# A change to a kernel

A Trainium2 kernel in Tile for eight cores. Each change is traced through the code before it is run; then its result is given, and at the end why.

## The inputs

From the reference program:

~~~python
kernel_name = 'mk_adj_preln_d1_adj_r2_a31870'
_drawn_inputs = setup_float32
def setup_float32(seed: int=0):
    np.random.seed(seed)
    _w = jnp.asarray
    def _rec_inputs():
        import jax
        import jax.numpy as jnp
        _gk = jax.random.key(0)
        x = -0.001547 + 1.001 * jax.random.normal(jax.random.fold_in(_gk, 1), (1354, 64), jnp.float32)
        _w = (1.0 + jnp.arange(1354, dtype=jnp.float32)) ** (-0.5)
        _w = _w / _w.mean()
        _pij = jnp.clip(0.0118168 * _w[:, None] * _w[None, :], 0.0, 1.0)
        _a = jax.random.uniform(jax.random.fold_in(_gk, 2), (1354, 1354)) < _pij
        _a = jnp.logical_or(_a, jnp.eye(1354, dtype=bool))
        _af = _a.astype(jnp.float32)
        _af = _af * jax.random.uniform(jax.random.fold_in(_gk, 3), (1354, 1354), jnp.float32, 0.05, 1)
        adj = _af
        return (x, adj)
    x, adj = _rec_inputs()
    def _L0_gnn_setup():
        import jax, jax.numpy as jnp
        import numpy as np
        def _laplacian(A):
            d = jnp.sum(A, axis=-1)
            dinv = 1.0 / jnp.sqrt(d)
            return A * dinv[:, None] * dinv[None, :]
        def _poly(A, theta):
            t = jax.nn.sigmoid(theta)
            N = A.shape[-1]
            P = jnp.eye(N, dtype=A.dtype)
            seg = P
            for i in range(theta.shape[0]):
                seg = seg @ A
                P = P + seg * t[i]
            return P
        key = jax.random.key(0)
        k1, k2, k3, k4 = jax.random.split(key, 4)
        N, DIN, DOUT, K_CHEB = (2048, 64, 64, 2)
        return {'x': jax.random.normal(k1, (N, DIN), dtype=jnp.float32), 'A': jax.random.uniform(k2, (N, N), dtype=jnp.float32), 'theta': jax.random.normal(k3, (K_CHEB,), dtype=jnp.float32), 'W': jax.random.normal(k4, (DOUT, DIN), dtype=jnp.float32) / np.float32(np.sqrt(DIN)), 'b': jnp.zeros((DOUT,), dtype=jnp.float32), 'k': 4}
    _L0_gnn_all = _L0_gnn_setup()
    _L0_gnn_in = {k: v for k, v in _L0_gnn_all.items() if k in ('theta', 'W', 'b')}
    del _L0_gnn_all
    return {'x': x, 'adj': adj, 'L0_gnn_theta': _L0_gnn_in['theta'], 'L0_gnn_W': _L0_gnn_in['W'], 'L0_gnn_b': _L0_gnn_in['b']}
def setup_float32(seed=0):
    import zlib
    import numpy as np
    out = dict(_drawn_inputs(seed))
    spreads = {'L0_gnn_b': (0.0, 0.1)}
    factors = {'L0_gnn_theta': 64.0}
    for name, (base, spread) in spreads.items():
        noise = np.random.default_rng([zlib.crc32(name.encode()), seed]).standard_normal(out[name].shape)
        drawn = base * np.exp(spread * noise) if base else spread * noise
        out[name] = jnp.asarray(drawn.astype(out[name].dtype))
    for name, factor in factors.items():
        out[name] = (out[name] * factor).astype(out[name].dtype)
    return out
def setup_inputs():
    return {k: jnp.asarray(v).astype(jnp.bfloat16) for k, v in setup_float32(0).items()}
~~~

## The kernel

This version passes the check below.

~~~python
import numpy as np
import ml_dtypes
import concourse.bass as bass
from concourse import mybir
F32 = mybir.dt.float32
BF = mybir.dt.bfloat16
AL = mybir.AluOpType
AF = mybir.ActivationFunctionType
AX = mybir.AxisListType
N = 1354
NT = 11
B2 = 1018
KP = [128] * 8 + [112] * 3
BC = [512, 512, 330]
ZO = [0, 512, 768, 1024, 1226]
ZW = [512, 256, 256, 202, 128]
NEG = -(1.0 - 2.0 ** -22)
SWD = [256, 256, 224]
def input_shard_spec():
    return {}
def kernel(tc, ins, outs):
    nc = tc.nc
    x, A, theta, W, b = (ins[k] for k in ("x", "adj", "L0_gnn_theta", "L0_gnn_W", "L0_gnn_b"))
    out = outs[0]
    bf = ml_dtypes.bfloat16
    e2 = np.zeros((42, 98 + 336), np.float32)
    for i in range(42):
        e2[i, 98 + 112 * (i // 14) + i % 14] = 1.0
    e2_tab = nc.inline_tensor(e2.astype(bf), name="e2_tab")
    with tc.sbuf_pool(name="sb", bufs=1) as sb, tc.psum_pool(name="ps", bufs=1) as ps, tc.manual_schedule():
        def T(shape, dt, name):
            return sb.tile(shape, dt, name=name)
        def bank(name, tag, dt=F32):
            return ps.tile([128, 512 if dt == F32 else 1024], dt, name=name, tag=tag)
        Ac1 = T([128, N], BF, "Ac1")
        T2f = T([128, N], BF, "T2f")
        At = [T([128, NT, BC[i]], BF, f"At{i}") for i in range(3)]
        IB = T([128, 128], BF, "IB")
        E2 = T([106, 224], BF, "E2")
        SW = T([106, 106], F32, "SW")
        th = T([128, 2], BF, "th")
        t = T([128, 2], F32, "t")
        bb = T([128, 64], BF, "bb")
        Wn = T([64, 64], BF, "Wn")
        xo = T([128, 2, 64], BF, "xo")
        zl = T([128, 128], BF, "zl")
        on = T([128, 128], BF, "on")
        zr = T([128, 512], BF, "zr")
        KD = T([128, NT], F32, "KD")
        V2 = T([128, NT], BF, "V2")
        Q2 = T([128, 3, 2], BF, "Q2")
        QA = T([128, 8, 2], BF, "QA")
        qb2 = T([106, 736], F32, "qb2")
        g = T([128, NT, 64], BF, "g")
        YG1 = T([128, 8, 64], BF, "YG1")
        YG2 = T([112, 3, 64], BF, "YG2")
        own_d = T([128, 2], F32, "own_d")
        d1h = T([128, 3], F32, "d1h")
        eps = T([128, 1], F32, "eps")
        d2s = T([106, 1], F32, "d2s")
        dum = T([128, 1], F32, "dum")
        ee = T([128, 2], F32, "ee")
        nth = T([128, 2], F32, "nth")
        jnk = T([128, N], BF, "jnk")
        jnk2 = T([42, N], BF, "jnk2")
        qb = T([128, N], F32, "qb")
        Z1 = T([128, N + 32], F32, "Z1")
        Z2 = T([106, 736], F32, "Z2")
        def own1(src, c0, c1, i):
            return src[0:1024, c0:c1].rearrange("(p c) d -> p c d", c=8)[:, bass.ds(i, 1), :].rearrange(
                "p c d -> p (c d)")
        def own2(src, c0, c1, i):
            v = src[B2:N, c0:c1].rearrange("(t c p) d -> t c p d", t=3, c=8)
            return v[:, bass.ds(i, 1), :, :].rearrange("t c p d -> t (c p) d")
        def ktile(ap, s):
            if s < 8:
                return ap[:, 0:1024].rearrange("p (a c) -> p c a", c=8)[:, s, :]
            return ap[:, B2 + 112 * (s - 8):B2 + 112 * (s - 7)]
        hist = []
        def dma(depth, out_, in_, eng=None):
            i = (eng or nc.sync).dma_start(out=out_, in_=in_)
            if depth and len(hist) >= depth:
                tc.add_manual_dep(i.ins, hist[-depth].ins.name, mybir.DependencyInfo(
                    mybir.DependencyClass.Sync, mybir.DependencyReason.DATA), reason="pace loads")
            hist.append(i)
        def after(op):
            tc.add_manual_dep(hist[-1].ins, op.ins.name, mybir.DependencyInfo(
                mybir.DependencyClass.Sync, mybir.DependencyReason.DATA), reason="pace loads")
        def load(depth, s0, s1, i, eng=None):
            p = KP[s0]
            c0, c1 = 512 * i, 512 * i + BC[i]
            if s0 < 8:
                src = A[0:1024, c0:c1].rearrange("(a c) d -> a c d", c=8)[:, s0:s1, :]
            else:
                r = B2 + 112 * (s0 - 8)
                src = A[r:r + 112 * (s1 - s0), c0:c1].rearrange("(s a) d -> a s d", a=112)
            dma(depth, At[i][0:p, s0:s1, :], src, eng)
        nc.vector.memset(T2f[32:64, :], 0.0)
        nc.vector.memset(d2s[:], 0.0)
        nc.vector.memset(own_d[:], 1.0)
        nc.gpsimd.memset(zl[:], 0.0)
        nc.gpsimd.memset(zr[:], 0.0)
        nc.gpsimd.dma_start(out=th[:], in_=theta[:].unsqueeze(0).broadcast_to([128, 2]))
        nc.gpsimd.memset(IB[:], 0.0)
        nc.gpsimd.affine_select(out=IB[:], in_=IB[:], compare_op=AL.not_equal, fill=1.0, base=0,
                                pattern=[[-1, 128]], channel_multiplier=1)
        nc.gpsimd.memset(ee[:], float(np.e))
        nc.gpsimd.memset(KD[:, 8:NT], 1.0)
        nc.gpsimd.memset(eps[:], 1e-5)
        nc.gpsimd.memset(dum[:], 1.0)
        nc.vector.memset(Z2[:], 0.0)
        nc.vector.memset(qb2[:], 0.0)
        nc.vector.memset(SW[:], 0.0)
        nc.vector.memset(E2[:], 0.0)
        pidv = nc.vector.partition_id()
        for arm in tc.SwitchCoreId([mybir.EngineType.SP, mybir.EngineType.Pool], n=512):
            me = arm.logical % 8
            nc.gpsimd.dma_start(out=xo[:, 0, :], in_=own1(x, 0, 64, me))
            nc.gpsimd.dma_start(out=xo[0:42, 1, :], in_=own2(x, 0, 64, me))
            nc.sync.dma_start(out=Ac1[:, 0:1024], in_=own1(A, 0, 1024, me))
            nc.sync.dma_start(out=Ac1[:, 1024:N], in_=own1(A, 1024, N, me))
            nc.sync.dma_start(out=T2f[0:42, :], in_=own2(A, 0, N, me))
            for s in range(4):
                load(0, s, s + 1, 0)
            for o, c0, c1 in ((0, 4, 1024), (1020, 1132, N)):
                nc.sync.dma_start(out=T2f[64:106, o:o + c1 - c0], in_=own2(A, c0, c1, me))
            hist.clear()
        with tc.collective(replica_groups=[list(range(8))], sems=7,
                           shared_outs=[KD[:], V2[:], Q2[:], QA[:], g[:], YG1[:], YG2[:]]) as cc:
            sem = cc.sems
            def gather(i, o1, o2, K1, K2, K):
                i1 = cc.remote_dma_broadcast_einops(K1, o1, remote_sem=sem[i], repeat="R p f -> S p R f")
                i2 = cc.remote_dma_broadcast_einops(K2, o2, remote_sem=sem[i],
                                                    repeat="R (t p) f -> S (R p) t f", sizes={"p": 14})
                cc.wait_inc(sem[i], i1 + i2, acquire=[K[:]])
            nc.gpsimd.tensor_scalar(out=nth[:], in0=th[:], scalar1=-1.0, scalar2=88.0, op0=AL.mult, op1=AL.min)
            nc.gpsimd.tensor_tensor(out=nth[:], in0=ee[:], in1=nth[:], op=AL.pow)
            U1 = [bank(f"U1_{i}", f"u1_{i}") for i in range(2)] + [None, bank("U1_2", "u1_2")]
            U2 = [bank(f"U2_{i}", f"u2_{i}") for i in range(3)]
            for u, w in ((U1[0], 512), (U2[0], 256), (U1[1], 512), (U2[1], 256), (U2[2], 256), (U1[3], 512)):
                nc.tensor.matmul(u[:, 0:w], zl[:], zr[:, 0:w], start=True, stop=True, skip_group_check=True)
            def warm(n, w=512, i=3):
                for _ in range(n):
                    nc.tensor.matmul(U1[i][:, 0:w], zl[:], zr[:, 0:w], start=True, stop=True, skip_group_check=True)
            warm(1, 256)
            nc.scalar.activation(dum[:], dum[:], AF.Abs_reciprocal_sqrt)
            AT = T([128, NT, 170], BF, "AT")
            pA = bank("pA0", "A", BF)
            pB = bank("pB0", "B", BF)
            def rowsum(j, src, acc):
                return nc.vector.tensor_scalar(out=j, in0=src, scalar1=1.0, scalar2=0.0, op0=AL.mult, op1=AL.add,
                                        accum_out=acc)
            stt = T([128, 2, 6], F32, "stt")
            mv = T([128, 2, 2], F32, "mv")
            rs = T([128, 2], F32, "rs")
            hh = T([128, 2, 64], BF, "hh")
            hT = T([128, 256], BF, "hT")
            WT = T([128, 64], BF, "WT")
            go = T([128, 2, 64], BF, "go")
            xb = T([128, 2, 64], F32, "xb")
            PO = [128, 42]
            rdo = T([128, 2], F32, "rdo")
            sd = T([128, 2], F32, "sd")
            al = T([128, 2], F32, "al")
            ga = T([128, 2], F32, "ga")
            rowsum(jnk[:, 0:1024], Ac1[:, 0:1024], d1h[:, 0:1])
            r2 = nc.scalar.activation(jnk[:, 1024:N], Ac1[:, 1024:N], AF.Identity, accum_out=d1h[:, 1:2])
            rowsum(jnk2[:], T2f[0:42, :], own_d[0:42, 1:2])
            od = nc.vector.tensor_add(own_d[:, 0:1], d1h[:, 0:1], d1h[:, 1:2])
            load(0, 4, 5, 0)
            after(od)
            for s in range(5, NT):
                load(6, s, s + 1, 0)
            for s0, s1 in ((0, 1), (1, 2), (2, 3), (3, 4), (4, 5), (5, 6), (6, 7), (7, 8), (8, 10), (10, 11)):
                load(6, s0, s1, 1)
            for s0, s1 in ((0, 2), (2, 4), (4, 6), (6, 8), (8, 10), (10, 11)):
                load(5, s0, s1, 2)
            gather(0, own_d[:, 0:1], own_d[0:42, 1:2], KD[:, 0:8].unsqueeze(2), KD[0:112, 8:NT].unsqueeze(2), KD)
            for s in range(8):
                nc.tensor.transpose(pA[:, s * 128:(s + 1) * 128], ktile(Ac1[:], s), IB[:])
            for s in range(NT):
                nc.tensor.transpose(pB[0:KP[s], s * 42:(s + 1) * 42], ktile(T2f[0:42, :], s), IB[0:42, 0:42])
            pC = bank("pC0", "u1_2", BF)
            for s in range(8, NT):
                nc.tensor.transpose(pC[0:112, (s - 8) * 128:(s - 7) * 128], ktile(Ac1[:], s), IB[:])
            def feat(r):
                p = PO[r]
                nc.vector.bn_stats(out=stt[0:p, r, :], in_=xo[0:p, r, :])
                nc.vector.bn_aggr(out=mv[0:p, r, :], in_=stt[0:p, r, :])
                nc.vector.tensor_scalar(out=hh[0:p, r, :], in0=xo[0:p, r, :], scalar1=mv[0:p, r, 0:1], scalar2=0.0,
                                        op0=AL.subtract, op1=AL.max)
            def pre1(i):
                nc.scalar.activation(U1[i][:, 0:ZW[i]], Ac1[:, ZO[i]:ZO[i] + ZW[i]], AF.Identity, scale=t[:, 0:1])
            def pre2(i):
                if i < 2:
                    nc.scalar.activation(
                        U2[i][0:106, 0:256].rearrange("p (a c) -> p a c", c=4),
                        T2f[0:106, 512 * i:512 * i + 512].rearrange("p (a c) -> p a c", c=8)[:, :, 0:4],
                        AF.Identity, scale=t[0:106, 0:1])
                else:
                    nc.scalar.activation(U2[i][0:106, 0:224], T2f[0:106, B2:1242], AF.Identity, scale=t[0:106, 0:1])
            nc.scalar.copy(AT[:, 0:4, 42:170], pA[:, 0:512].rearrange("p (s c) -> p s c", c=128))
            nc.scalar.copy(AT[:, 4:8, 42:170], pA[:, 512:1024].rearrange("p (s c) -> p s c", c=128))
            nc.vector.tensor_scalar_add(nth[:], nth[:], 1.0)
            nc.vector.reciprocal(t[:], nth[:])
            nc.vector.tensor_copy(AT[:, 0:8, 0:42], pB[:, 0:336].rearrange("p (s c) -> p s c", c=42))
            rd = T([128, NT], F32, "rd")
            V1 = T([128, NT], BF, "V1")
            rdt = T([128, NT], F32, "rdt")
            nc.vector.tensor_copy(AT[0:112, 8:NT, 0:42], pB[0:112, 336:462].rearrange("p (s c) -> p s c", c=42))
            nc.scalar.copy(AT[0:112, 8:NT, 42:170], pC[0:112, 0:384].rearrange("p (s c) -> p s c", c=128))
            nc.scalar.activation(V1[:], KD[:], AF.Abs_reciprocal_sqrt)
            nc.vector.reciprocal(rd[:], KD[:])
            nc.vector.reciprocal(rdo[:], own_d[:])
            nc.gpsimd.memset(AT[0:6, 8, :], 0.0)
            nc.gpsimd.tensor_scalar_mul(rdt[:], rd[:], t[:, 1:2])
            def diag(i):
                lo, hi = ((0, 64), (64, 96), (96, 128))[i]
                v = U1[i][:, 0:ZW[i]].rearrange("p (a c) -> p a c", c=8)[lo:hi, :, bass.ds(pidv, 1)].rearrange(
                    "p a c -> p (a c)")
                nc.vector.scalar_tensor_tensor(out=v, in0=IB[lo:hi, lo:hi], scalar=own_d[lo:hi, 0:1], in1=v,
                                               op0=AL.mult, op1=AL.add)
            warm(2, i=1)
            def matvec(V, nm, tag):
                s_ = bank(nm, tag)
                for c, o in ((0, 42), (1, 0)):
                    for s in range(NT):
                        p = KP[s]
                        nc.tensor.matmul(s_[:, c:c + 1], AT[0:p, s, o:o + 128], V[0:p, s:s + 1],
                                         start=(s == 0), stop=(s == NT - 1))
                return s_
            L = T([128, NT, 170], BF, "L")
            def lscale(s, eng, two=False):
                p = KP[s]
                if two:
                    eng.tensor_scalar(out=L[0:p, s, :], in0=AT[0:p, s, :], scalar1=rd[0:p, s:s + 1],
                                      scalar2=t[0:p, 1:2], op0=AL.mult, op1=AL.mult)
                elif eng is nc.scalar:
                    nc.scalar.activation(L[0:p, s, :], AT[0:p, s, :], AF.Identity, scale=rdt[0:p, s:s + 1])
                else:
                    eng.tensor_scalar_mul(L[0:p, s, :], AT[0:p, s, :], rdt[0:p, s:s + 1])
            def main1(i, ks):
                for s in ks:
                    nc.tensor.matmul(U1[i][:, 0:ZW[i]], L[0:KP[s], s, 42:170],
                                     At[ZO[i] // 512][0:KP[s], s, ZO[i] % 512:ZO[i] % 512 + ZW[i]],
                                     start=False, stop=(s == NT - 1), skip_group_check=True)
            def main2(i, ks):
                for s in ks:
                    p = KP[s]
                    kw = dict(start=False, stop=(s == NT - 1), skip_group_check=True)
                    if i < 2:
                        v = At[i][0:p, s, :].rearrange("p (a c) -> p a c", c=8)
                        nc.tensor.matmul(U2[i][0:42, 0:256], L[0:p, s, 0:42], v[:, :, 0:4], **kw)
                        nc.tensor.matmul(U2[i][64:106, 0:256], L[0:p, s, 0:42], v[:, :, 4:8], **kw)
                    else:
                        nc.tensor.matmul(U2[i][0:42, 6:168], L[0:p, s, 0:42], At[2][0:p, s, 0:162], **kw)
                        nc.tensor.matmul(U2[i][64:106, 56:224], L[0:p, s, 0:42], At[2][0:p, s, 162:330], **kw)
            pre1(0)
            lscale(0, nc.vector, True)
            lscale(1, nc.vector, True)
            mv1 = matvec(V1, "mv1", "B")
            lscale(2, nc.vector)
            Vo = T([128, 2], BF, "Vo")
            be = T([128, 2], F32, "be")
            nc.vector.tensor_mul(Vo[:], mv1[:, 0:2], rdo[:])
            gather(1, Vo[:, 0:1], Vo[0:42, 1:2], V2[:, 0:8].unsqueeze(2), V2[0:112, 8:NT].unsqueeze(2), V2)
            for s, e in ((3, 1), (4, 0), (5, 0), (6, 1)):
                lscale(s, nc.scalar if e else nc.vector)
            main1(0, range(0, 7))
            nc.gpsimd.dma_start(out=Wn[:], in_=W[:, :])
            nc.gpsimd.dma_start(out=d2s[64:106, :], in_=own_d[0:42, 1:2])
            pidg = nc.gpsimd.partition_id()
            for o, a, c in ((0, 0, 0), (64, 168, 56)):
                nc.gpsimd.dma_start(out=E2[o:o + 42, c:c + 168], in_=e2_tab[:, bass.ds(98 + a - pidg * 14, 168)])
            nc.gpsimd.tensor_copy(SW[0:42, 64:106], IB[0:42, 0:42])
            nc.gpsimd.tensor_copy(SW[64:106, 0:42], IB[64:106, 64:106])
            nc.gpsimd.dma_start(out=bb[:], in_=b[:].unsqueeze(0).broadcast_to([128, 64]))
            for s, e in ((7, 0), (8, 0), (9, 1), (10, 0)):
                lscale(s, nc.scalar if e else nc.vector)
            nc.scalar.activation(sd[:], own_d[:], AF.Abs_reciprocal_sqrt)
            nc.vector.tensor_mul(sd[:], sd[:], own_d[:])
            nc.vector.tensor_scalar_mul(ga[:], sd[:], t[:, 0:1])
            nc.vector.tensor_scalar_mul(al[:], sd[:], t[:, 1:2])
            nc.vector.tensor_mul(be[:], mv1[:, 0:2], ga[:])
            nc.vector.tensor_add(be[:], be[:], own_d[:])
            pre1(1)
            pre2(0)
            diag(1)
            nc.vector.tensor_copy(d2s[0:42, :], own_d[0:42, 1:2])
            feat(0)
            nc.vector.memset(hT[:], 0.0)
            nc.vector.memset(WT[:], 0.0)
            mv2 = matvec(V2, "mv2", "A")
            qo = T([128, 2], F32, "qo")
            Qo = T([128, 2, 2], BF, "Qo")
            for r in range(2):
                nc.scalar.activation(qo[:, r:r + 1], mv2[:, r:r + 1], AF.Abs_reciprocal_sqrt, scale=al[:, r:r + 1],
                                     bias=be[:, r:r + 1])
                with nc.allow_low_precision("high part of a two-part value"):
                    nc.vector.tensor_copy(Qo[:, r, 0:1], qo[:, r:r + 1])
                nc.vector.tensor_sub(Qo[:, r, 1:2], qo[:, r:r + 1], Qo[:, r, 0:1])
            inc = cc.remote_dma_broadcast_einops(QA[:], Qo[:, 0, :], remote_sem=sem[2], repeat="R p f -> S p R f")
            cc.wait_inc(sem[2], inc, acquire=[QA[:]])
            inc = cc.remote_dma_broadcast_einops(Q2[0:112, :, :], Qo[0:42, 1, :], remote_sem=sem[6],
                                                 repeat="R (t p) f -> S (R p) t f", sizes={"p": 14})
            cc.wait_inc(sem[6], inc, acquire=[Q2[:]])
            pre2(1)
            main1(0, range(7, NT))
            pre2(2)
            feat(1)
            nc.vector.memset(on[:], 1.0)
            nc.vector.scalar_tensor_tensor(out=U2[2][0:106, 0:224], in0=E2[:], scalar=d2s[:], in1=U2[2][0:106, 0:224],
                                           op0=AL.mult, op1=AL.add)
            diag(0)
            def qcopy(i, pq):
                nc.scalar.copy(qb[:, 512 * i:512 * i + BC[i]], pq[:, 0:BC[i]])
                c0 = 256 * i
                if i < 2:
                    v = qb[:, 512 * i:512 * i + 512].rearrange("p (a c) -> p a c", c=8)
                    for lo, c in ((0, 0), (64, 4)):
                        nc.gpsimd.tensor_copy(qb2[lo:lo + 42, c0:c0 + 256].rearrange("p (a c) -> p a c", c=4),
                                              v[lo:lo + 42, :, c:c + 4])
                else:
                    nc.gpsimd.tensor_copy(qb2[0:42, c0 + 6:c0 + 168], qb[0:42, 1024:1186])
                    nc.gpsimd.tensor_copy(qb2[64:106, c0 + 56:c0 + 224], qb[64:106, 1186:N])
            def expand01():
                pq = [bank("pq0", "A"), bank("pq1", "B")]
                for s in range(8):
                    for h in range(2):
                        for i in range(2):
                            r = slice(64 * i, 64 * i + 64)
                            nc.tensor.matmul(pq[i][:].rearrange("p (a c) -> p c a", c=8)[:, s, :],
                                             QA[r, s, h:h + 1].broadcast_to([64, 128]), IB[r, r],
                                             start=(h == 0), stop=(h == 1))
                return pq
            def expand2(tag):
                pq = bank("pq2", tag)
                for s in range(8, NT):
                    a = 6 if s == 8 else 0
                    c = B2 + 112 * (s - 8) + a - 1024
                    for h in range(2):
                        nc.tensor.matmul(pq[:, c:c + 112 - a], Q2[0:112, s - 8, h:h + 1].broadcast_to([112, 128]),
                                         IB[0:112, a:112], start=(h == 0), stop=(h == 1))
                return pq
            c2 = T([106, 48], F32, "c2")
            m2 = c2[:, 0:24].rearrange("p (a b) -> p a b", b=8)
            f1 = T([128, 8], F32, "f1")
            f2 = T([106, 8], F32, "f2")
            def zmul1(i):
                c0, c1 = ZO[i], ZO[i] + ZW[i]
                nc.vector.tensor_mul(Z1[:, c0:c1], U1[i][:, 0:ZW[i]], qb[:, c0:c1])
            def zmax1(i):
                nc.vector.max(out=Z1[:, N + 8 * i:N + 8 * i + 8], in_=Z1[:, ZO[i]:ZO[i] + ZW[i]])
            def zmul2(i):
                c0, w = 256 * i, SWD[i]
                nc.vector.tensor_mul(Z2[:, c0:c0 + w], U2[i][0:106, 0:w], qb2[:, c0:c0 + w])
            def zmax2(i):
                nc.vector.max(out=m2[:, i, :], in_=Z2[:, 256 * i:256 * i + SWD[i]])
            M1 = T([128, N], BF, "M1")
            M2 = T([106, 736], BF, "M2")
            MT1 = T([128, NT, 128], BF, "MT1")
            MT2 = T([128, 6, 106], BF, "MT2")
            R2 = T([106, 736], BF, "R2")
            D2 = T([106, 106], BF, "D2")
            R1 = T([128, 336], BF, "R1")
            S1 = T([128, 336], BF, "S1")
            D1 = T([128, 128], BF, "D1")
            nf1 = T([128, 1], F32, "nf1")
            nf2 = T([106, 1], F32, "nf2")
            def mask(Mt, Zt, f, c0, c1):
                nc.vector.scalar_tensor_tensor(out=Mt[:, c0:c1], in0=Zt[:, c0:c1], scalar=f[:, 3:4],
                                               in1=Zt[:, c0:c1], op0=AL.is_ge, op1=AL.mult)
            main2(0, range(0, NT))
            pf = bank("pf", "u1_2", BF)
            nc.tensor.transpose(pf[0:64, 0:128], hh[:, 0, :], IB[:])
            nc.tensor.transpose(pf[0:64, 128:170], hh[0:42, 1, :], IB[0:42, 0:42])
            nc.tensor.transpose(pf[0:64, 192:256], Wn[:], IB[0:64, 0:64])
            nc.scalar.copy(hT[0:64, 0:170], pf[0:64, 0:170])
            nc.scalar.copy(WT[0:64, :], pf[0:64, 192:256])
            for r in range(2):
                nc.scalar.activation(rs[0:PO[r], r:r + 1], mv[0:PO[r], r, 1:2], AF.Abs_reciprocal_sqrt, bias=eps[0:PO[r], :])
            pq = expand01()
            qcopy(0, pq[0])
            qcopy(1, pq[1])
            zmul1(0)
            zmul2(0)
            zmax1(0)
            zmax2(0)
            main2(1, range(0, NT))
            pg = bank("pg", "u1_2")
            nc.tensor.matmul(pg[:, 0:64], hT[:, 0:128], WT[:], start=True, stop=True)
            nc.tensor.matmul(pg[:, 64:128], hT[:, 128:256], WT[:], start=True, stop=True)
            pq2 = expand2("A")
            nc.scalar.activation(go[:, 0, :], pg[:, 0:64], AF.Identity, scale=rs[:, 0:1])
            nc.scalar.activation(go[0:42, 1, :], pg[0:42, 64:128], AF.Identity, scale=rs[0:42, 1:2])
            qcopy(2, pq2)
            gather(3, go[:, 0, :], go[0:42, 1, :], g[:, 0:8, :], g[0:112, 8:NT, :], g)
            U1[2] = bank("U1_1b", "u2_0")
            pre1(2)
            diag(2)
            zmul2(1)
            zmax2(1)
            U1.append(bank("U1_3", "u2_1"))
            main1(1, range(NT))
            U1[3] = bank("U1_2b", "u1_2")
            warm(1, ZW[3])
            zmul1(1)
            pre1(3)
            pre1(4)
            nc.gpsimd.tensor_tensor(out=xb[:, 0, :], in0=xo[:, 0, :], in1=bb[:], op=AL.add)
            nc.gpsimd.tensor_tensor(out=xb[0:42, 1, :], in0=xo[0:42, 1, :], in1=bb[0:42], op=AL.add)
            nc.gpsimd.memset(g[0:6, 8, :], 0.0)
            main2(2, range(NT))
            zmul2(2)
            zmax2(2)
            zmax1(1)
            main1(2, range(0, 9))
            s_ = bank("sw", "B")
            nc.tensor.matmul(s_[0:106, 0:24], SW[:], c2[:, 0:24], start=True, stop=True)
            main1(2, range(9, NT))
            nc.vector.tensor_copy(c2[:, 24:48], s_[0:106, 0:24])
            nc.vector.max(out=f2[:], in_=c2[:])
            zmul1(2)
            nc.gpsimd.tensor_scalar_mul(nf2[:], f2[:, 3:4], NEG)
            nc.gpsimd.tensor_scalar(out=M2[:, 512:736], in0=Z2[:, 512:736], scalar1=f2[:, 3:4], scalar2=f2[:, 3:4],
                                    op0=AL.is_ge, op1=AL.mult)
            nc.gpsimd.tensor_scalar(out=D2[:], in0=IB[0:106, 0:106], scalar1=f2[:, 3:4], scalar2=0.5, op0=AL.mult,
                                    op1=AL.mult)
            nc.scalar.activation(R2[:], Z2[:], AF.Relu, bias=nf2[:])
            nc.scalar.activation(M2[:, 0:512], Z2[:, 0:512], AF.Sign, bias=nf2[:])
            zmax1(2)
            def rs_trans(pm, ks, D, n, ones, parts=(0, 1)):
                q = len(ks)
                o = pm[:, 0:q * 128].rearrange("p (s c) -> p s c", c=128)[:, :, 0:n]
                if ones and 0 in parts:
                    nc.tensor.matmul(o, on[0:n, :], D[:].unsqueeze(1).broadcast_to([n, q, n]), start=True, stop=False,
                                     skip_group_check=True)
                for h in parts:
                    for j, (a, b, p) in enumerate(ks):
                        nc.tensor.matmul(o[0:p, j, :], (a, b)[h], (IB, D)[h][0:n, 0:n],
                                         start=(not ones and h == 0 and j == 0), stop=(h == 1), skip_group_check=True)
            pms = []
            def mtrans2():
                for lo, hi, tag in ((4, 6, "u2_2"), (0, 2, "A"), (2, 4, "u1_0")):
                    pm = bank(f"pm2_{lo}", tag)
                    ks = []
                    for k in range(lo, hi):
                        if k < 4:
                            v = [X[:, 0:512].rearrange("p (a c) -> p c a", c=4)[:, k, :] for X in (R2, M2)]
                        else:
                            v = [X[:, 512 + 112 * (k - 4):624 + 112 * (k - 4)] for X in (R2, M2)]
                        ks.append((v[0], v[1], 128 if k < 4 else 112))
                    rs_trans(pm, ks, D2 if lo < 4 else IB, 106, lo < 4)
                    pms.append(pm)
            def mevac2(h):
                lo, hi, p = ((4, 6, 112), (0, 2, 128), (2, 4, 128))[h]
                nc.scalar.copy(MT2[0:p, lo:hi, :],
                               pms[h][0:p, 0:(hi - lo) * 128].rearrange("p (s c) -> p s c", c=128)[:, :, 0:106])
            main1(3, range(0, NT))
            main1(4, range(0, NT))
            zmul1(3)
            zmax1(3)
            mtrans2()
            mevac2(0)
            zmul1(4)
            nc.vector.max(out=f1[:], in_=Z1[:, ZO[4]:N + 32])
            def mask1(k0, k1):
                if k0 == 8:
                    nc.vector.scalar_tensor_tensor(out=M1[:, 1024:N], in0=Z1[:, 1024:N], scalar=f1[:, 3:4],
                                                   in1=Z1[:, 1024:N], op0=AL.is_ge, op1=AL.mult)
                    return
                z = Z1[:, 0:1024].rearrange("p (a c) -> p a c", c=8)[:, :, k0:k1]
                m = M1[:, 0:1024].rearrange("p (a c) -> p a c", c=8)[:, :, k0:k1]
                nc.vector.scalar_tensor_tensor(out=m, in0=z, scalar=f1[:, 3:4], in1=z, op0=AL.is_ge, op1=AL.mult)
            y1 = bank("y1", "B")
            y2 = bank("y2", "u1_1")
            prods = [(4, 0, 8), (4, 64, 9), (5, 0, 9), (5, 64, 10)]
            prods += [(k, o, k + (4 if o else 0)) for k in range(4) for o in (0, 64)]
            yo1 = T([128, 64], BF, "yo1")
            yo2 = T([42, 64], BF, "yo2")
            yt2 = T([42, 64], F32, "yt2")
            first1 = [True]
            def ymm1(ss, last=False):
                for s in ss:
                    nc.tensor.matmul(y1[:, 0:64], MT1[0:KP[s], s, :], g[0:KP[s], s, :], start=first1[0],
                                     stop=(last and s == ss[-1]))
                    first1[0] = False
            def trans1(tag, ss):
                pm = bank(f"pm1_{ss[0]}", tag, BF)
                for k, s in enumerate(ss):
                    nc.tensor.transpose(pm[0:KP[s], k * 128:(k + 1) * 128], ktile(M1[:], s), IB[:])
                return pm
            def evac1(pm, ss, eng):
                p = KP[ss[0]]
                d, v = MT1[0:p, ss[0]:ss[-1] + 1, :], pm[0:p, 0:len(ss) * 128].rearrange("p (s c) -> p s c", c=128)
                if eng is nc.scalar:
                    nc.scalar.copy(d, v)
                else:
                    nc.vector.tensor_copy(d, v)
            nc.gpsimd.tensor_scalar(out=S1[:], in0=Z1[:, B2:N], scalar1=f1[:, 3:4], scalar2=None, op0=AL.is_ge)
            mask1(0, 3)
            mask1(3, 6)
            mask1(6, 8)
            mevac2(1)
            nc.scalar.activation(nf1[:], f1[:, 3:4], AF.Identity, scale=-1.0)
            mevac2(2)
            nc.scalar.activation(R1[:], Z1[:, B2:N], AF.Relu, bias=nf1[:])
            nc.scalar.activation(D1[:], IB[:], AF.Identity, scale=f1[:, 3:4])
            for k, (c, o, s) in enumerate(prods):
                nc.tensor.matmul(y2[0:42, 0:64], MT2[0:KP[s], c, o:o + 42], g[0:KP[s], s, :], start=(k == 0),
                                 stop=(k == len(prods) - 1))
            pmA = trans1("u2_0", (0, 1, 2))
            evac1(pmA, (0, 1, 2), nc.scalar)
            nc.scalar.activation(yt2[:], y2[0:42, 0:64], AF.Identity, scale=qo[0:42, 1:2])
            pm = bank("pm1_8", "u1_2")
            kc = [(R1[:, 112 * k:112 * k + 112], S1[:, 112 * k:112 * k + 112], 112) for k in range(3)]
            rs_trans(pm, kc, D1, 128, False, (0,))
            pmB = trans1("u2_1", (3, 4, 5))
            evac1(pmB, (3, 4, 5), nc.vector)
            rs_trans(pm, kc, D1, 128, False, (1,))
            nc.scalar.copy(MT1[0:112, 8:NT, :], pm[0:112, 0:384].rearrange("p (s c) -> p s c", c=128))
            pmC = trans1("A", (6, 7))
            evac1(pmC, (6, 7), nc.vector)
            nc.gpsimd.tensor_tensor(out=yo2[:], in0=yt2[:], in1=xb[0:42, 1, :], op=AL.add)
            i2 = cc.remote_dma_broadcast_einops(YG2[:], yo2[:], remote_sem=sem[4],
                                                repeat="R (t p) f -> S (R p) t f", sizes={"p": 14})
            ymm1((0, 1, 2))
            ymm1((3, 4, 5))
            ymm1((8, 9, 10))
            ymm1((6, 7), True)
            nc.vector.scalar_tensor_tensor(out=yo1[:], in0=y1[:, 0:64], scalar=qo[:, 0:1], in1=xb[:, 0, :],
                                           op0=AL.mult, op1=AL.add)
            i1 = cc.remote_dma_broadcast_einops(YG1[:], yo1[:], remote_sem=sem[5], repeat="R p f -> S p R f")
            cc.wait_inc(sem[4], i2, acquire=[YG2[:]])
            cc.wait_inc(sem[5], i1, acquire=[YG1[:]])
        nc.scalar.dma_start(out=out[1130:N, :].rearrange("(t p) d -> p t d", p=112), in_=YG2[:, 1:3, :])
        nc.scalar.dma_start(out=out[1024:1130, :], in_=YG2[6:112, 0, :])
        nc.sync.dma_start(out=out[0:1024, :].rearrange("(p c) d -> p c d", c=8), in_=YG1[:])
~~~

## The check

Each version is built for the chip and then run in the instruction-level simulator with its race detector on. The run must end, and the outputs must be finite and agree with the reference within bounds. A version can fail by a data race, a semaphore race, a deadlock, NaN or inf, wrong values, a read of memory that it has not written, or a refusal by the build. The simulator fills memory that was never written with NaN and refuses most reads of bytes that still belong to an earlier tile. Tile gives a tile its slot at its first write; tiles of one tag take their slots in the order in which the code first writes them, while other ready work may be reordered; a deadlock over slots is found when the kernel is built.

## Change 1, to the kernel above

~~~diff
--- before.py
+++ after.py
@@ -167,22 +167,22 @@
             r2 = nc.scalar.activation(jnk[:, 1024:N], Ac1[:, 1024:N], AF.Identity, accum_out=d1h[:, 1:2])
             rowsum(jnk2[:], T2f[0:42, :], own_d[0:42, 1:2])
             od = nc.vector.tensor_add(own_d[:, 0:1], d1h[:, 0:1], d1h[:, 1:2])
+            gather(0, own_d[:, 0:1], own_d[0:42, 1:2], KD[:, 0:8].unsqueeze(2), KD[0:112, 8:NT].unsqueeze(2), KD)
+            for s in range(8):
+                nc.tensor.transpose(pA[:, s * 128:(s + 1) * 128], ktile(Ac1[:], s), IB[:])
+            pC = bank("pC0", "u1_2", BF)
+            for s in range(8, NT):
+                nc.tensor.transpose(pC[0:112, (s - 8) * 128:(s - 7) * 128], ktile(Ac1[:], s), IB[:])
+            tb = [nc.tensor.transpose(pB[0:KP[s], s * 42:(s + 1) * 42], ktile(T2f[0:42, :], s), IB[0:42, 0:42])
+                  for s in range(NT)]
             load(0, 4, 5, 0)
-            after(od)
+            after(tb[2])
             for s in range(5, NT):
                 load(6, s, s + 1, 0)
             for s0, s1 in ((0, 1), (1, 2), (2, 3), (3, 4), (4, 5), (5, 6), (6, 7), (7, 8), (8, 10), (10, 11)):
                 load(6, s0, s1, 1)
             for s0, s1 in ((0, 2), (2, 4), (4, 6), (6, 8), (8, 10), (10, 11)):
                 load(5, s0, s1, 2)
-            gather(0, own_d[:, 0:1], own_d[0:42, 1:2], KD[:, 0:8].unsqueeze(2), KD[0:112, 8:NT].unsqueeze(2), KD)
-            for s in range(8):
-                nc.tensor.transpose(pA[:, s * 128:(s + 1) * 128], ktile(Ac1[:], s), IB[:])
-            for s in range(NT):
-                nc.tensor.transpose(pB[0:KP[s], s * 42:(s + 1) * 42], ktile(T2f[0:42, :], s), IB[0:42, 0:42])
-            pC = bank("pC0", "u1_2", BF)
-            for s in range(8, NT):
-                nc.tensor.transpose(pC[0:112, (s - 8) * 128:(s - 7) * 128], ktile(Ac1[:], s), IB[:])
             def feat(r):
                 p = PO[r]
                 nc.vector.bn_stats(out=stt[0:p, r, :], in_=xo[0:p, r, :])
@@ -287,9 +287,6 @@
             pre2(0)
             diag(1)
             nc.vector.tensor_copy(d2s[0:42, :], own_d[0:42, 1:2])
-            feat(0)
-            nc.vector.memset(hT[:], 0.0)
-            nc.vector.memset(WT[:], 0.0)
             mv2 = matvec(V2, "mv2", "A")
             qo = T([128, 2], F32, "qo")
             Qo = T([128, 2, 2], BF, "Qo")
@@ -307,7 +304,12 @@
             pre2(1)
             main1(0, range(7, NT))
             pre2(2)
+            nc.vector.memset(hT[:], 0.0)
+            nc.vector.memset(WT[:], 0.0)
+            feat(0)
             feat(1)
+            for r in range(2):
+                nc.scalar.activation(rs[0:PO[r], r:r + 1], mv[0:PO[r], r, 1:2], AF.Abs_reciprocal_sqrt, bias=eps[0:PO[r], :])
             nc.vector.memset(on[:], 1.0)
             nc.vector.scalar_tensor_tensor(out=U2[2][0:106, 0:224], in0=E2[:], scalar=d2s[:], in1=U2[2][0:106, 0:224],
                                            op0=AL.mult, op1=AL.add)
@@ -377,9 +379,11 @@
             nc.tensor.transpose(pf[0:64, 192:256], Wn[:], IB[0:64, 0:64])
             nc.scalar.copy(hT[0:64, 0:170], pf[0:64, 0:170])
             nc.scalar.copy(WT[0:64, :], pf[0:64, 192:256])
-            for r in range(2):
-                nc.scalar.activation(rs[0:PO[r], r:r + 1], mv[0:PO[r], r, 1:2], AF.Abs_reciprocal_sqrt, bias=eps[0:PO[r], :])
             pq = expand01()
+            pq2 = expand2("u1_2")
+            pg = pq2[:, 330:458]
+            nc.tensor.matmul(pg[:, 0:64], hT[:, 0:128], WT[:], start=True, stop=True)
+            nc.tensor.matmul(pg[:, 64:128], hT[:, 128:256], WT[:], start=True, stop=True)
             qcopy(0, pq[0])
             qcopy(1, pq[1])
             zmul1(0)
@@ -387,10 +391,6 @@
             zmax1(0)
             zmax2(0)
             main2(1, range(0, NT))
-            pg = bank("pg", "u1_2")
-            nc.tensor.matmul(pg[:, 0:64], hT[:, 0:128], WT[:], start=True, stop=True)
-            nc.tensor.matmul(pg[:, 64:128], hT[:, 128:256], WT[:], start=True, stop=True)
-            pq2 = expand2("A")
             nc.scalar.activation(go[:, 0, :], pg[:, 0:64], AF.Identity, scale=rs[:, 0:1])
             nc.scalar.activation(go[0:42, 1, :], pg[0:42, 64:128], AF.Identity, scale=rs[0:42, 1:2])
             qcopy(2, pq2)
~~~

### Trace

1. Hunks in order.
 - Hunk 1: `gather(0, ...)` and the `pA`, `pC`, `pB` transposes move ahead of the paced loads. `pC` (tag `u1_2`) now precedes `pB` (tag `B`), the `pB` transposes are kept in list `tb`, and `after(od)` becomes `after(tb[2])`.
 - Hunk 2: `feat(0)` and the `hT`, `WT` memsets leave their place before `mv2`.
 - Hunk 3: they return after `pre2(2)`, with the two `rs` activations after `feat(1)`.
 - Hunk 4: the `rs` loop goes from after `pf`; `expand2` takes tag `u1_2` instead of `A`, and `pg` becomes `pq2[:, 330:458]`, its two matmuls moved up.
 - Hunk 5: the old `pg` bank, its matmuls and `expand2("A")` go.

2. Hunk 1, pacing. Can the load wait on something that waits on the load? `load(0, 4, 5, 0)` waits for `tb[2]`, which reads `T2f[0:42]` and `IB`. `T2f` is loaded inside the switch arm, ahead on the sync queue; `IB` comes from gpsimd. No transpose in `tb`, `pA` or `pC` reads `At`. `hist` is cleared per arm, so after the first load it holds one entry, and `hist[-1]` is that load. For s=5..10, `load(6, ...)` appends entries 2 to 7; s=10 is the first to find six entries and waits for the s=4 load. These counts are as before. No cycle.

3. Is gather 0 valid this early? `own_d[:, 0:1]` is written by `od` and `own_d[0:42, 1:2]` by the `jnk2` rowsum, both above. Where the `wait_inc` executes is not printed. Even if it held the load queue, the KD sends need only `own_d`, so each core sends without any later load. Closed.

4. Order on `u1_2`: the tile `U1_2` is written by the zeroing matmul and `warm(1, 256)`, then `pC`. The later `warm(2, i=1)` uses `U1[1]`. `pC` is read by the scalar copy into `AT[0:112, 8:NT, 42:170]`, `pB` by two vector copies, all still below the transposes. The swap touches separate banks.

5. Hunks 2 and 3: does anything read `hT`, `WT`, `hh` or `mv` before the new place? First readers are the `pf` transposes (`hh`) and the `rs` activations (`mv`), both later. `hT` and `WT` are zeroed on vector before the scalar copies into rows 0:64, so rows 64:128 and columns 170:256 stay zero. `rs` reads `mv[..., 1:2]` right after `feat(1)`, and `eps` is set at the start.

6. Could scalar and vector wait on each other there? Scalar runs qo, `pre2(1)`, `pre2(2)`, then `rs`, which waits on `feat`. Vector runs the `Qo` pieces (needing qo), memsets, both `feat`, then the `U2[2]` update needing `pre2(2)`, which scalar has already issued. Every wait points backwards in program order.

7. Hunk 4, columns. `expand2`: s=8 gives a=6, c=0, width 106; s=9 gives c=106, ending 218; s=10 gives c=218, ending 330. `pg` is 330:458, its halves 330:394 and 394:458. The 512-column fp32 bank holds both with no overlap.

8. Does the `start=True` of `pg` spoil `pq2`? The Trainium skill's PSUM page says the first matmul of a group clears bits over the whole bank, not data, and that bits matter only to a later matmul without that flag. Each s has h=0 start and h=1 stop back to back, so all three groups are finished before `pg`. Both `pg` matmuls are single start/stop groups. Data survive for `qcopy(2, pq2)`, which reads 0:330.

9. Bank sharing between engines: scalar's first read is `go[:, 0, :]` from `pg`, dependent on matmuls issued after `expand2`. The PE page states matmuls complete in program order, and nothing on PE writes this bank again until `U1_2b`. That tile's `warm(1, ZW[3])` waits for `go` and `qcopy(2)`, whose inputs precede it.

10. Slots: `pf` is released by the `hT` and `WT` copies, and the `pg` matmuls need those copies anyway. `pq2` waits for them on PE, while scalar waits only for `pf` transposes already issued. Tag `A` is now pA0, mv2, pq0, pm2_0, pmC; `pq0` is freed by `qcopy(0)`. PE now meets `Q2` before `main2(1)`; its `sem[6]` wait and sends depend only on `Qo`, so no later PE work is needed.

11. Weighing: no fault was found in order, bits, slots or values. The riskiest new access is `pg` inside the `pq2` bank, closed by `start=(h == 0), stop=(h == 1)` in `expand2` finishing every group first. The residue is the unseen queue of the collective helper. Forecast: the version should pass.

Verdict before the run: it passes the check (chance of passing: 90 in 100).

### Result

The version passed the check.

## Why change 1 passed

A near version read memory that it had not written, or went out of bounds:

~~~text
concourse.bass_interp.WorkerFailure: Worker process crashed during simulation: 1 (exit code 1), 2 (exit code 1), 3 (exit code 1), 4 (exit code 1), 5 (exit code 1), 8 (exit code 1)
Worker 1 raised RuntimeError: Attempt to read data for sbuf tensor mv_5814 (id: 44) accessed memory that's uninitialized
(The other workers' errors are in this exception's `raised`, and on stderr.)
~~~

From that version to this one:

~~~diff
--- before.py
+++ after.py
@@ -305,10 +305,10 @@
             main1(0, range(7, NT))
             pre2(2)
-            for r in range(2):
-                nc.scalar.activation(rs[0:PO[r], r:r + 1], mv[0:PO[r], r, 1:2], AF.Abs_reciprocal_sqrt, bias=eps[0:PO[r], :])
             nc.vector.memset(hT[:], 0.0)
             nc.vector.memset(WT[:], 0.0)
             feat(0)
             feat(1)
+            for r in range(2):
+                nc.scalar.activation(rs[0:PO[r], r:r + 1], mv[0:PO[r], r, 1:2], AF.Abs_reciprocal_sqrt, bias=eps[0:PO[r], :])
             nc.vector.memset(on[:], 1.0)
             nc.vector.scalar_tensor_tensor(out=U2[2][0:106, 0:224], in0=E2[:], scalar=d2s[:], in1=U2[2][0:106, 0:224],
~~~

The easiest place to break is the moved `rs` loop. It reads `mv[0:PO[r], r, 1:2]`, and the only writer of `mv` is `bn_aggr` inside `feat(r)`. This change moves `feat(0)` below `mv2` and takes the `rs` loop from its old place after `pf`, so both now sit after `pre2(2)`. `feat(0)` and `feat(1)` precede the loop, so Tile's access history has a writer for each read and orders ScalarE after VectorE.

The near version had the same lines with the loop ahead of `feat(0)`. No earlier line wrote `mv`, so the reads had no producer to wait for. The message names this tensor: `sbuf tensor mv_5814` "accessed memory that's uninitialized". It does not name the instruction; likely it is the activation with r = 0, the first to read. The deciding rule comes from the code's order and the message: a read gets a producer only if the write stands earlier in the program.

The other risk, `pg` inside `pq2`'s bank, is safe because the last matmul of every `expand2` group, the one with h = 1, is issued before `pg` starts. By the PSUM page `first_mm` clears bits, not data. The groups use columns 0 to 330 and 330 to 458.

On a chip. No chip run of this version is shown, and a pass in the simulator leaves that open.

The trace in hindsight. Step 5 decided it: it checked that `rs` comes "right after `feat(1)`", the very order that the near version lacked. No conclusion is false, but step 5 errs in one detail: the first reader of `mv` is not the `rs` activation but the `tensor_scalar` inside `feat`, which reads `mv[0:p, r, 0:1]` right behind its own `bn_aggr` and so moved with its writer. The recounts hold: s=10 is the first load to find six entries, and `expand2` ends at 106, 218 and 330. Step 3 left open "Where the wait_inc executes", and step 11 left the helper's queue; for the wait, the answer does not come from the result: by default `cc.wait_inc` executes nothing and holds no engine, and this core's later accesses of the acquired buffers wait. Step 11 ranked the `pg` bank as the riskiest access, whereas the near run shows the `rs` order was the fragile one.

To carry over. When a change moves both a statistics helper and the activation that reads its result, find the last writer of each operand at the new place, for every r, and confirm that it stands above the read in program order.
